# A change to a kernel

A Trainium2 kernel in raw Bass. Each change is traced through the code before it is run; then its result is given, and at the end why.

## The reference

~~~python
import numpy as np
import jax
import jax.numpy as jnp
def _softmax(x, axis=-1):
    return jax.nn.softmax(x, axis=axis)
def _gelu(x):
    return jax.nn.gelu(x, approximate=True)
def _silu(x):
    return jax.nn.silu(x)
def _sigmoid(x):
    return jax.nn.sigmoid(x)
def _layernorm(x, axis=-1, eps=1e-05):
    m = jnp.mean(x, axis=axis, keepdims=True)
    v = jnp.var(x, axis=axis, keepdims=True)
    return (x - m) / jnp.sqrt(v + eps)
def _scatter_add(tgt, idx, src, axis=0):
    return tgt.at[idx].add(src)
def _segment_sum(src, seg, n):
    return jax.ops.segment_sum(src, seg, n)
kernel_name = 'mk_adj_resnorm_d1_adj_r2_46f6d3'
def setup_inputs(seed: int=0):
    np.random.seed(seed)
    _w = jnp.asarray
    def _rec_inputs():
        import jax
        import jax.numpy as jnp
        _gk = jax.random.key(seed)
        x = -0.000929 + 1 * jax.random.normal(jax.random.fold_in(_gk, 1), (8192, 128), jnp.float32)
        _a = jax.random.bernoulli(jax.random.fold_in(_gk, 2), 0.000488281, (8192, 8192))
        _a = jnp.logical_or(_a, jnp.swapaxes(_a, -1, -2))
        _a = jnp.logical_or(_a, jnp.eye(8192, dtype=bool))
        _af = _a.astype(jnp.float32)
        _af = _af * jax.random.uniform(jax.random.fold_in(_gk, 3), (8192, 8192), jnp.float32, 0.05, 1)
        adj = _af
        return (x, adj)
    x, adj = _rec_inputs()
    def _L0_gnn_setup():
        import jax, jax.numpy as jnp
        import numpy as np
        N, IN_F, OUT_F = (4096, 128, 128)
        key = jax.random.key(seed)
        k1, k2, k3 = jax.random.split(key, 3)
        x = jax.random.normal(k1, (N, IN_F), dtype=jnp.float32)
        adj = jax.random.uniform(k2, (N, N), dtype=jnp.float32)
        limit = np.sqrt(6.0 / (IN_F + OUT_F)).astype(np.float32)
        weight = jax.random.uniform(k3, (IN_F, OUT_F), dtype=jnp.float32, minval=-limit, maxval=limit)
        return {'x': x, 'adj': adj, 'weight': weight}
    _L0_gnn_all = _L0_gnn_setup()
    _L0_gnn_in = {k: v for k, v in _L0_gnn_all.items() if k in ('weight',)}
    del _L0_gnn_all
    return {'x': x, 'adj': adj, 'L0_gnn_weight': _L0_gnn_in['weight']}
def reference(x, adj, L0_gnn_weight):
    import jax
    import jax.numpy as jnp
    def _L0_gnn_ref(x, adj, weight):
        import jax, jax.numpy as jnp
        import numpy as np
        N, IN_F, OUT_F = (4096, 128, 128)
        degree = jnp.sum(adj, axis=1)
        d_is = degree ** (-0.5)
        normalized_adj = d_is[:, None] * adj * d_is[None, :]
        support = x @ weight
        out = normalized_adj @ support
        return out
    x = _layernorm(x + _L0_gnn_ref(x, adj, L0_gnn_weight), axis=-1)
    return x
_drawn_inputs = setup_inputs
def setup_inputs(seed=0):
    import zlib
    import numpy as np
    out = dict(_drawn_inputs(seed))
    spreads = {}
    factors = {}
    for name, (base, spread) in spreads.items():
        noise = np.random.default_rng([zlib.crc32(name.encode()), seed]).standard_normal(out[name].shape)
        drawn = base * np.exp(spread * noise) if base else spread * noise
        out[name] = jnp.asarray(drawn.astype(out[name].dtype))
    for name, factor in factors.items():
        out[name] = (out[name] * factor).astype(out[name].dtype)
    return out
~~~

## The kernel

This version passes the check below.

~~~python
from contextlib import ExitStack
import concourse.bass as bass
from concourse import mybir
F32 = mybir.dt.float32
F32R = mybir.dt.float32r
ALU = mybir.AluOpType
ACT = mybir.ActivationFunctionType
AX_X = mybir.AxisListType.X
P = 128
N = 8192
F = 128
B = 4
C = B * P
S = N // C
NEAR = 3
RING = 4
BANKS = 4
FAR_RING = 6
EPS = 1e-5
LOAD_TIME = 0.85
LOAD_LATENCY = 0.55
SUM_TIME = 0.7
SPLIT_TIME = 0.75
SPLIT_SOONER = 1.5
FOLD_LATER = 0.6
KEPT_FIRST, KEPT_STEP = 1, 3
XR = 8
X_ROW = S - 1 - 2 * NEAR
OLD = 12
TAIL = 2
FIRST_SPLIT = 11
SPLIT_AT = {k: [1, 2, 4, 6, 7, 9, 11, 13] for k in range(FIRST_SPLIT, S - 1)}
SPLIT_RING = 2
SPLITS = len(SPLIT_AT[FIRST_SPLIT])
CACHE_AT = [d * (d + 1) // 2 for d in range(NEAR + 1)]
CACHE_SLOTS = CACHE_AT[NEAR] + NEAR + 1
def cached_count(k):
    return 1 + min(NEAR, k)
def stream_count(k):
    return S - cached_count(k)
def stream_before(k):
    return sum(stream_count(t) for t in range(k))
def far_count(r):
    return max(0, S - 1 - NEAR - r)
def kept_count(r):
    return min(NEAR, S - 1 - r) + 1
def is_split(k, pos):
    return k in SPLIT_AT and pos in SPLIT_AT[k]
def split_index(k, pos):
    return B * (SPLITS * (k - FIRST_SPLIT) + SPLIT_AT[FIRST_SPLIT].index(pos))
def split_before(k, pos):
    at = split_index(k, pos) // B - SPLIT_RING
    if at < 0:
        return None
    k = FIRST_SPLIT + at // SPLITS
    return k, SPLIT_AT[k][at % SPLITS]
def split_slot(k, pos):
    return split_index(k, pos) // B % SPLIT_RING
def load_order(k):
    kept = [("kept", d) for d in range(kept_count(k + 1))] if k + 1 < S else []
    far = [("far", n) for n in range(far_count(k + 1))] if k + 1 < S else []
    if k < 0:
        out = []
        while kept or far:
            out += kept[:1] + far[:3]
            kept, far = kept[1:], far[3:]
        return out
    streams = [("stream", m) for m in range(stream_count(k))]
    head = cached_count(k) + 1
    extras = far[:head] + kept + far[head:]
    out, room, extras = streams[:RING] + extras[:head], streams[RING:-TAIL], extras[head:]
    for i, s in enumerate(room):
        out += extras[len(extras) * i // len(room):len(extras) * (i + 1) // len(room)]
        out.append(s)
    return out + streams[-TAIL:]
def vector_order():
    order = []
    loads_end = 0.0
    end = {}
    freed = []
    last_end = 0.0
    scaled_at = 0.0
    def product(k, pos, begin):
        nonlocal last_end
        last_end = max(last_end, begin, scaled_at) + (SPLIT_TIME if is_split(k, pos) else 1)
        end[k, pos] = last_end
        order.append((last_end + FOLD_LATER, "fold", k, pos))
        if is_split(k, pos):
            order.append((last_end - SPLIT_TIME - SPLIT_SOONER, "split", k, pos))
    for k in range(S):
        row_there = last_end
        kept_there = []
        for pos in range(cached_count(k)):
            product(k, pos, last_end)
        for kind, m in load_order(k):
            begin = loads_end
            if kind == "stream" and len(freed) >= RING:
                begin = max(begin, freed[-RING])
            if kind == "kept" and (k, m) in end and k >= m:
                begin = max(begin, end[k, m])
            loads_end = begin + LOAD_TIME
            there = loads_end + LOAD_LATENCY
            if kind == "kept":
                kept_there.append(there)
            if kind == "stream":
                if k + 1 + m < S:
                    order.append((there, "stream", k, m))
                product(k, cached_count(k) + m, there)
                freed.append(last_end)
            else:
                row_there = there
        for d, there in enumerate(kept_there):
            at = max(there, end[k, KEPT_FIRST + KEPT_STEP * d])
            order.append((at, "kept", k + 1, d))
            row_there = max(row_there, at)
        if k + 1 < S:
            at = max(row_there + SUM_TIME, end[k, S - TAIL - 1]) + 0.2
            order.append((at, "degree", k + 1, 0))
            scaled_at = at + 1
    return [work for _, *work in sorted(order, key=lambda work: work[0])]
def gnn_layernorm(nc, adj_t, adj_n, x_t, x_n, weight, out):
    with ExitStack() as ctx:
        def sb(name, shape):
            return ctx.enter_context(nc.sbuf_tensor(name, shape, F32))
        def psum(name, shape):
            return ctx.enter_context(nc.psum_tensor(name, shape, F32))
        def sem(name):
            return ctx.enter_context(nc.semaphore(name))
        stream = sb("stream", [P, RING, B, C])
        cache = sb("cache", [P, CACHE_SLOTS * B * C])
        out_acc = sb("out_acc", [P, N])
        pair_sum = sb("pair_sum", [P, 2, C])
        quad_sum = sb("quad_sum", [P, 2, C])
        row_parts = sb("row_parts", [P, C])
        scaled = sb("scaled", [P, 2, B, F])
        xt = sb("xt", [P, C])
        w_sb = sb("w_sb", [P, F])
        ident = sb("ident", [P, P])
        ones = sb("ones", [P, 1])
        minus_half = sb("minus_half", [P, B])
        far_parts = sb("far_parts", [P, B, S])
        far_sum = sb("far_sum", [P, B])
        degree = sb("degree", [P, B])
        d_is = sb("d_is", [P, S, B])
        stats = sb("stats", [P, 2, B, 6])
        mean_var = sb("mean_var", [P, 2, B, 2])
        var_eps = sb("var_eps", [P, 2, B])
        rstd = sb("rstd", [P, 2, B])
        shift = sb("shift", [P, 2, B])
        row_acc_new = sb("row_acc_new", [P, S - OLD, C])
        with nc.sbuf_tensor("natural", [P, FAR_RING, C], F32) as natural:
            with nc.sbuf_tensor("row_acc_old", [P, OLD, C], F32) as row_acc_old:
                pass
        hi = ctx.enter_context(nc.sbuf_tensor("hi", [P, SPLIT_RING, B, C], F32R))
        lo = ctx.enter_context(nc.sbuf_tensor("lo", [P, SPLIT_RING, B, C], F32R))
        s_hi = ctx.enter_context(nc.sbuf_tensor("s_hi", [P, B, F], F32R))
        s_lo = ctx.enter_context(nc.sbuf_tensor("s_lo", [P, B, F], F32R))
        def row_acc(r):
            return row_acc_old[:, r, :] if r < OLD else row_acc_new[:, r - OLD, :]
        stage = row_acc_new[:, 0:2, :]
        y = row_acc_new[:, 2:4, :].rearrange("p a (b f) -> p a b f", b=B)
        result_at = (CACHE_AT[NEAR] + (X_ROW + 2) % (NEAR + 1)) * B * C
        result = cache[:, result_at:result_at + 2 * B * F]\
            .rearrange("p (a b f) -> p a b f", a=2, b=B)
        x_at = (CACHE_AT[NEAR] + X_ROW % (NEAR + 1)) * B * C
        x_res = cache[:, x_at:x_at + XR * B * F].rearrange("p (a b f) -> p a b f", a=XR, b=B)
        prod = psum("prod", [P, BANKS, C])
        support = psum("support", [P, B, F])
        deg_ps = psum("deg_ps", [P, C])
        turned = psum("turned", [P, 2, B, F])
        stream_loaded = [sem(f"stream_loaded{i}") for i in range(RING)]
        kept_loaded = [sem(f"kept_loaded{i}") for i in range(NEAR + 1)]
        natural_loaded = [sem(f"natural_loaded{i}") for i in range(FAR_RING)]
        weight_loaded = sem("weight_loaded")
        xt_loaded = sem("xt_loaded")
        xres_loaded = [sem(f"xres_loaded{i}") for i in range(XR)]
        consts_ready = sem("consts_ready")
        ident_zero = sem("ident_zero")
        chunk_multiplied = sem("chunk_multiplied")
        chunk_folded = sem("chunk_folded")
        pair_done = sem("pair_done")
        quad_done = sem("quad_done")
        row_added = sem("row_added")
        natural_summed = sem("natural_summed")
        far_reduced = sem("far_reduced")
        row_parts_ready = sem("row_parts_ready")
        hi_ready = sem("hi_ready")
        lo_ready = sem("lo_ready")
        split_multiplied = sem("split_multiplied")
        s_hi_ready = sem("s_hi_ready")
        s_lo_ready = sem("s_lo_ready")
        support_ready = sem("support_ready")
        degree_parts_ready = sem("degree_parts_ready")
        degree_ready = sem("degree_ready")
        d_is_ready = sem("d_is_ready")
        scaled_ready = sem("scaled_ready")
        turned_ready = sem("turned_ready")
        y_ready = sem("y_ready")
        stats_ready = sem("stats_ready")
        mean_ready = sem("mean_ready")
        var_ready = sem("var_ready")
        rstd_ready = sem("rstd_ready")
        shift_ready = sem("shift_ready")
        result_ready = sem("result_ready")
        stored = [sem(f"stored{i}") for i in range(2)]
        def chunk_of(k, pos):
            n = cached_count(k)
            return k - pos if pos < n else (k + 1 + pos - n) % S
        def chunk_in(k, pos):
            if pos < cached_count(k):
                r = k - pos
                at = (CACHE_AT[pos] + r % (pos + 1)) * B * C
                return (cache[:, at:at + B * C].rearrange("p (b c) -> p b c", b=B),
                        kept_loaded[pos], 16 * (r + 1))
            q = stream_before(k) + pos - cached_count(k)
            return stream[:, q % RING, :, :], stream_loaded[q % RING], 16 * (q // RING + 1)
        def wait_split_used(engine, k, pos, b):
            before = split_before(k, pos)
            if before is None:
                return
            if b == B - 1:
                engine.wait_ge(chunk_multiplied, S * before[0] + before[1] + 1)
            else:
                engine.wait_ge(split_multiplied, split_index(*before) // B * (B - 1) + b + 1)
        order = vector_order()
        sums = [("kept", 0, d) for d in range(kept_count(0))]
        sums += [tuple(work) for work in order if work[0] in ("kept", "stream")]
        summed = {work: n for n, work in enumerate(sums)}
        block = ctx.enter_context(nc.Block())
        @block.sync
        def _(sp):
            sp.dma_start(w_sb[:, :], weight).then_inc(weight_loaded, 16)
            def load_xt(r):
                if r > 0:
                    sp.wait_ge(support_ready, r)
                sp.dma_start(xt[:, :], x_t[r]).then_inc(xt_loaded, 16)
            def load_x_res(p):
                if p >= XR:
                    sp.wait_ge(y_ready, B * (p - XR + 1))
                sp.dma_start(x_res[:, p % XR, :, :], x_n[chunk_of(S - 1, p)])\
                    .then_inc(xres_loaded[p % XR], 16)
            far_seen = 0
            load_xt(0)
            for k in range(-1, S):
                if k >= 0 and k + 1 < S:
                    load_xt(k + 1)
                if k == S - 2:
                    sp.wait_ge(chunk_multiplied, S * (X_ROW + 1 + NEAR) + NEAR + 1)
                    for p in range(XR):
                        load_x_res(p)
                for kind, m in load_order(k):
                    if kind == "stream":
                        q = stream_before(k) + m
                        if q >= RING:
                            kk, mm = k, m - RING
                            while mm < 0:
                                kk -= 1
                                mm += stream_count(kk)
                            sp.wait_ge(chunk_multiplied, S * kk + cached_count(kk) + mm + 1)
                            if ("stream", kk, mm) in summed:
                                sp.wait_ge(pair_done, summed["stream", kk, mm] + 1)
                        sp.dma_start(stream[:, q % RING, :, :], adj_t[k, (k + 1 + m) % S])\
                            .then_inc(stream_loaded[q % RING], 16)
                        if k == S - 1 and m >= 3 and XR + m - 3 < S:
                            load_x_res(XR + m - 3)
                    if kind == "kept":
                        r, d = k + 1, m
                        if r - d - 1 >= 0:
                            sp.wait_ge(chunk_multiplied, S * k + d + 1)
                        if r > 0:
                            sp.wait_ge(kept_loaded[d], 16 * r)
                        at = (CACHE_AT[d] + r % (d + 1)) * B * C
                        sp.dma_start(cache[:, at:at + B * C],
                                     adj_t[r + d, r].rearrange("p b c -> p (b c)"))\
                            .then_inc(kept_loaded[d], 16)
                    if kind == "far":
                        r, n = k + 1, m
                        for b in range(B):
                            z = B * far_seen + b
                            if z >= FAR_RING:
                                sp.wait_ge(natural_summed, z - FAR_RING + 1)
                            sp.dma_start(natural[:, z % FAR_RING, :],
                                         adj_n[r, r + NEAR + 1 + n, b])\
                                .then_inc(natural_loaded[z % FAR_RING], 16)
                        far_seen += 1
        @block.gpsimd
        def _(pool):
            nc.gpsimd.memset(ident[:, :], 0.0).then_inc(ident_zero, 1)
            nc.gpsimd.memset(ones[:, :], 1.0).then_inc(consts_ready, 1)
            nc.gpsimd.memset(minus_half[:, :], -0.5).then_inc(consts_ready, 1)
            pool.wait_ge(ident_zero, 1)
            nc.gpsimd.affine_select(out=ident[:, :], in_=ident[:, :], compare_op=ALU.not_equal,
                                    fill=1.0, base=0, pattern=[[-1, P]], channel_multiplier=1)\
                .then_inc(consts_ready, 1)
            pool.wait_ge(consts_ready, 3)
            for r in range(S):
                pool.wait_ge(degree_ready, r + 1)
                nc.gpsimd.tensor_tensor(d_is[:, r, :], degree[:, :], minus_half[:, :], ALU.pow)\
                    .then_inc(d_is_ready, 1)
            for p in range(S):
                pool.wait_ge(var_ready, p + 1)
                if p >= 2:
                    pool.wait_ge(result_ready, B * (p - 1))
                nc.gpsimd.tensor_tensor(rstd[:, p % 2, :], var_eps[:, p % 2, :], minus_half[:, :],
                                        ALU.pow).then_inc(rstd_ready, 1)
        @block.scalar
        def _(act):
            far_seen = [0]
            def sum_far_chunk(r, n):
                if n == 0 and r > 0:
                    act.wait_ge(far_reduced, r)
                for b in range(B):
                    z = B * far_seen[0] + b
                    act.wait_ge(natural_loaded[z % FAR_RING], 16 * (z // FAR_RING + 1))
                    block_in = natural[:, z % FAR_RING, :]
                    nc.scalar.activation(block_in, block_in, ACT.Copy,
                                         accum_out=far_parts[:, b, n:n + 1])\
                        .then_inc(natural_summed, 1)
                far_seen[0] += 1
            def scale_support(r):
                act.wait_ge(support_ready, r + 1)
                act.wait_ge(d_is_ready, r + 1)
                if r >= 2:
                    act.wait_ge(chunk_multiplied, S * (r - 1))
                for b in range(B):
                    nc.scalar.activation(scaled[:, r % 2, b, :], support[:, b, :], ACT.Copy,
                                         scale=d_is[:, r, b:b + 1]).then_inc(scaled_ready, 1)
                if r not in SPLIT_AT:
                    return
                if r > FIRST_SPLIT:
                    act.wait_ge(chunk_multiplied, S * (r - 1) + SPLIT_AT[r - 1][-1] + 1)
                else:
                    act.wait_ge(row_parts_ready, OLD)
                    act.wait_ge(natural_summed, B * sum(far_count(t) for t in range(S)))
                act.wait_ge(scaled_ready, B * (r + 1))
                nc.scalar.activation(s_hi[:, :, :], scaled[:, r % 2, :, :], ACT.Copy)\
                    .then_inc(s_hi_ready, 1)
            def split_high(k, pos):
                if not is_split(k, pos):
                    return
                chunk, loaded, count = chunk_in(k, pos)
                act.wait_ge(loaded, count)
                for b in range(B):
                    z = split_index(k, pos) + b
                    wait_split_used(act, k, pos, b)
                    nc.scalar.activation(hi[:, split_slot(k, pos), b, :], chunk[:, b, :],
                                         ACT.Copy)\
                        .then_inc(hi_ready, 1)
            def normalise(p):
                act.wait_ge(shift_ready, p + 1)
                if p >= 2:
                    act.wait_ge(stored[p % 2], 16 * (p // 2))
                for b in range(B):
                    nc.scalar.activation(result[:, p % 2, b, :], y[:, p % 2, b, :], ACT.Identity,
                                         scale=rstd[:, p % 2, b:b + 1],
                                         bias=shift[:, p % 2, b:b + 1]).then_inc(result_ready, 1)
                act.wait_ge(result_ready, B * (p + 1))
                act.dma_start(out[chunk_of(S - 1, p)], result[:, p % 2, :, :])\
                    .then_inc(stored[p % 2], 16)
            for k in range(-1, S - 1):
                if k >= 0:
                    for pos in range(cached_count(k)):
                        split_high(k, pos)
                for kind, m in load_order(k):
                    if kind == "far":
                        sum_far_chunk(k + 1, m)
                    if kind == "stream":
                        pos = cached_count(k) + m
                        if pos == S - TAIL:
                            scale_support(k + 1)
                        split_high(k, pos)
                if k < 0:
                    scale_support(0)
            LAG = 3
            for p in range(S + LAG):
                if p < S:
                    split_high(S - 1, p)
                if p >= LAG:
                    normalise(p - LAG)
            for i in range(2):
                act.wait_ge(stored[i], 16 * (S // 2))
        @block.tensor
        def _(pe):
            def prepare(r, first=False):
                pe.wait_ge(xt_loaded, 16 * (r + 1))
                if first:
                    pe.wait_ge(weight_loaded, 16)
                    pe.wait_ge(consts_ready, 3)
                else:
                    pe.wait_ge(scaled_ready, B * r)
                for b in range(B):
                    ins = nc.tensor.matmul(support[:, b, :], xt[:, b * P:(b + 1) * P], w_sb[:, :],
                                           start=True, stop=True)
                ins.then_inc(support_ready, 1)
                pe.wait_ge(row_parts_ready, r + 1)
                if not first:
                    pe.wait_ge(degree_ready, r)
                for b in range(B):
                    ins = nc.tensor.matmul(deg_ps[:, b:b + 1], row_parts[:, b * P:(b + 1) * P],
                                           ones[:, :], start=True, stop=True)
                ins.then_inc(degree_parts_ready, 1)
            def multiply(bank, s_k, chunk):
                for b in range(B):
                    ins = nc.tensor.matmul(prod[:, bank, :], s_k[:, b, :], chunk(b),
                                           start=(b == 0), stop=(b == B - 1))
                ins.then_inc(chunk_multiplied, 1)
            def multiply_split(bank, slot, index):
                for b in range(B):
                    pe.wait_ge(lo_ready, index + b + 1)
                    nc.tensor.matmul(prod[:, bank, :], s_hi[:, b, :], hi[:, slot, b, :],
                                     start=(b == 0), stop=False)
                    nc.tensor.matmul(prod[:, bank, :], s_lo[:, b, :], hi[:, slot, b, :],
                                     start=False, stop=False)
                    ins = nc.tensor.matmul(prod[:, bank, :], s_hi[:, b, :], lo[:, slot, b, :],
                                           start=False, stop=(b == B - 1))
                    ins.then_inc(split_multiplied if b < B - 1 else chunk_multiplied, 1)
            def turn(p):
                pe.wait_ge(chunk_folded, S * (S - 1) + p + 1)
                if p >= 2:
                    pe.wait_ge(y_ready, B * (p - 1))
                for b in range(B):
                    ins = nc.tensor.transpose(turned[:, p % 2, b, :],
                                              stage[:, p % 2, b * P:(b + 1) * P], ident[:, :])
                ins.then_inc(turned_ready, 1)
            def step(k, shape_of, last=False):
                pe.wait_ge(scaled_ready, B * (k + 1))
                n = cached_count(shape_of)
                for pos in range(S):
                    if is_split(shape_of, pos):
                        if pos == SPLIT_AT[shape_of][0]:
                            pe.wait_ge(s_lo_ready, k - FIRST_SPLIT + 1)
                    elif pos < n:
                        d = pos
                        r = k - d
                        pe.wait_ge(kept_loaded[d], 16 * (r + 1))
                        at = (CACHE_AT[d] + r % (d + 1)) * (B * C)
                        chunk = lambda b: cache[:, bass.ds(at + b * C, C)]
                    else:
                        q = stream_before(shape_of) + pos - n
                        rounds = q // RING + 1 + (k - shape_of) * (stream_count(shape_of) // RING)
                        pe.wait_ge(stream_loaded[q % RING], 16 * rounds)
                        chunk = lambda b: stream[:, q % RING, b, :]
                    if shape_of > 0 or pos >= BANKS:
                        pe.wait_ge(chunk_folded, S * k + pos + 1 - BANKS)
                    if is_split(shape_of, pos):
                        index = split_index(shape_of, pos) + B * SPLITS * (k - shape_of)
                        multiply_split(pos % BANKS, split_slot(shape_of, pos), index)
                    else:
                        multiply(pos % BANKS, scaled[:, shape_of % 2], chunk)
                    if pos == S - 1 - TAIL and not last:
                        prepare(k + 1)
                    if last and pos >= 1:
                        turn(pos - 1)
            prepare(0, first=True)
            for k in range(NEAR):
                step(k, k)
            with pe.Fori(NEAR, FIRST_SPLIT, 2) as k:
                step(k, NEAR)
                step(k + 1, NEAR + 1)
            with pe.Fori(FIRST_SPLIT, S - 1, 2) as k:
                step(k, FIRST_SPLIT)
                step(k + 1, FIRST_SPLIT + 1)
            step(S - 1, S - 1, last=True)
            turn(S - 1)
        @block.vector
        def _(dve):
            added = [0]
            waiting = []
            def add_row():
                if not waiting:
                    return
                n, r, last = waiting.pop()
                dve.wait_ge(quad_done, n + 1)
                if added[0]:
                    dve.wait_ge(row_added, added[0])
                if last and r > 0:
                    dve.wait_ge(degree_parts_ready, r)
                ins = nc.vector.tensor_tensor(row_parts[:, :] if last else row_acc(r),
                                              row_acc(r), quad_sum[:, n % 2, :], ALU.add)
                ins.then_inc(row_parts_ready if last else row_added, 1)
                if not last:
                    added[0] += 1
            def sum_chunk(n, chunk, r, first, last):
                if n:
                    dve.wait_ge(quad_done, n)
                nc.vector.tensor_tensor(pair_sum[:, :, :], chunk[:, 0:2, :], chunk[:, 2:4, :],
                                        ALU.add).then_inc(pair_done, 1)
                if added[0]:
                    dve.wait_ge(row_added, added[0])
                add_row()
                dve.wait_ge(pair_done, n + 1)
                nc.vector.tensor_tensor(row_acc(r) if first else quad_sum[:, n % 2, :],
                                        pair_sum[:, 0, :], pair_sum[:, 1, :],
                                        ALU.add).then_inc(quad_done, 1)
                if not first:
                    waiting.append((n, r, last))
                if last:
                    add_row()
            def fold(k, pos):
                i = chunk_of(k, pos)
                dve.wait_ge(chunk_multiplied, S * k + pos + 1)
                acc = out_acc[:, i * C:(i + 1) * C]
                if k == 0:
                    ins = nc.vector.tensor_copy(acc, prod[:, pos % BANKS, :])
                else:
                    dve.wait_ge(chunk_folded, S * k + pos - (S - BANKS) + 1)
                    target = acc
                    if k == S - 1:
                        target = stage[:, pos % 2, :]
                        if pos >= 2:
                            dve.wait_ge(turned_ready, pos - 1)
                    ins = nc.vector.tensor_tensor(target, prod[:, pos % BANKS, :], acc, ALU.add)
                ins.then_inc(chunk_folded, 1)
            def split_low(k, pos):
                if pos == SPLIT_AT[k][0]:
                    dve.wait_ge(s_hi_ready, k - FIRST_SPLIT + 1)
                    if k > FIRST_SPLIT:
                        dve.wait_ge(chunk_multiplied, S * (k - 1) + SPLIT_AT[k - 1][-1] + 1)
                    nc.vector.tensor_tensor(s_lo[:, :, :], scaled[:, k % 2, :, :],
                                            s_hi[:, :, :].bitcast(F32), ALU.subtract)\
                        .then_inc(s_lo_ready, 1)
                chunk, loaded, count = chunk_in(k, pos)
                dve.wait_ge(loaded, count)
                for b in range(B):
                    z = split_index(k, pos) + b
                    dve.wait_ge(hi_ready, z + 1)
                    wait_split_used(dve, k, pos, b)
                    slot = split_slot(k, pos)
                    nc.vector.tensor_tensor(lo[:, slot, b, :], chunk[:, b, :],
                                            hi[:, slot, b, :].bitcast(F32), ALU.subtract)\
                        .then_inc(lo_ready, 1)
            def sum_far(r):
                dve.wait_ge(natural_summed, B * sum(far_count(t) for t in range(r + 1)))
                nc.vector.tensor_reduce(far_sum[:, :], far_parts[:, :, 0:far_count(r)], AX_X,
                                        ALU.add).then_inc(far_reduced, 1)
            def finish_degree(r):
                dve.wait_ge(degree_parts_ready, r + 1)
                if r > 0:
                    dve.wait_ge(d_is_ready, r)
                if far_count(r):
                    dve.wait_ge(far_reduced, r + 1)
                    ins = nc.vector.tensor_tensor(degree[:, :], deg_ps[:, 0:B], far_sum[:, :],
                                                  ALU.add)
                else:
                    ins = nc.vector.tensor_copy(degree[:, :], deg_ps[:, 0:B])
                ins.then_inc(degree_ready, 1)
            def sum_kept(r, d):
                dve.wait_ge(kept_loaded[d], 16 * (r + 1))
                at = (CACHE_AT[d] + r % (d + 1)) * B * C
                slot = cache[:, at:at + B * C]\
                    .rearrange("p (b c) -> p b c", b=B)
                sum_chunk(summed["kept", r, d], slot, r, r == 0 and d == 0,
                          d == kept_count(r) - 1)
            def sum_stream(k, m):
                q = stream_before(k) + m
                dve.wait_ge(stream_loaded[q % RING], 16 * (q // RING + 1))
                sum_chunk(summed["stream", k, m], stream[:, q % RING, :, :], k + 1 + m, k == 0,
                          False)
            for d in range(kept_count(0)):
                sum_kept(0, d)
            sum_far(0)
            finish_degree(0)
            last_step = order.index(["fold", S - 1, 0])
            for what, a, b in order[:last_step]:
                if what == "kept":
                    sum_kept(a, b)
                if what == "stream":
                    sum_stream(a, b)
                if what == "fold":
                    fold(a, b)
                if what == "split":
                    split_low(a, b)
                if what == "degree":
                    if far_count(a):
                        sum_far(a)
                    finish_degree(a)
            def residual(p):
                i = chunk_of(S - 1, p)
                dve.wait_ge(turned_ready, p + 1)
                dve.wait_ge(xres_loaded[p % XR], 16 * (p // XR + 1))
                if p >= 2:
                    dve.wait_ge(result_ready, B * (p - 1))
                for b in range(B):
                    nc.vector.scalar_tensor_tensor(
                        out=y[:, p % 2, b, :], in0=turned[:, p % 2, b, :],
                        scalar=d_is[:, i, b:b + 1], in1=x_res[:, p % XR, b, :],
                        op0=ALU.mult, op1=ALU.add).then_inc(y_ready, 1)
                for b in range(B):
                    dve.wait_ge(y_ready, B * p + b + 1)
                    nc.vector.bn_stats(stats[:, p % 2, b, :], y[:, p % 2, b, :])\
                        .then_inc(stats_ready, 1)
                for b in range(B):
                    dve.wait_ge(stats_ready, B * p + b + 1)
                    nc.vector.bn_aggr(mean_var[:, p % 2, b, :], stats[:, p % 2, b, :])\
                        .then_inc(mean_ready, 1)
                dve.wait_ge(mean_ready, B * (p + 1))
                nc.vector.tensor_scalar(var_eps[:, p % 2, :], mean_var[:, p % 2, :, 1], EPS, None,
                                        ALU.add).then_inc(var_ready, 1)
            def shift_mean(p):
                dve.wait_ge(rstd_ready, p + 1)
                nc.vector.scalar_tensor_tensor(
                    out=shift[:, p % 2, :], in0=mean_var[:, p % 2, :, 0], scalar=-1.0,
                    in1=rstd[:, p % 2, :], op0=ALU.mult, op1=ALU.mult).then_inc(shift_ready, 1)
            for p in range(S):
                fold(S - 1, p)
                if p >= 1:
                    residual(p - 1)
                    shift_mean(p - 1)
            residual(S - 1)
            shift_mean(S - 1)
def kernel(x, adj, L0_gnn_weight):
    import numpy as np
    import concourse.bacc as bacc
    from concourse.bass_utils import run_bass_kernel_spmd
    x, adj = np.asarray(x), np.asarray(adj)
    blocks = adj.reshape(S, B, P, S, B, P)
    arrays = {
        "adj_t": np.ascontiguousarray(blocks.transpose(3, 0, 5, 4, 1, 2)).reshape(S, S, P, B, C),
        "adj_n": np.ascontiguousarray(blocks.transpose(0, 3, 1, 2, 4, 5)).reshape(S, S, B, P, C),
        "x_t": np.ascontiguousarray(x.reshape(S, C, F).transpose(0, 2, 1)),
        "x_n": np.ascontiguousarray(x.reshape(S, B, P, F).transpose(0, 2, 1, 3)),
        "weight": np.ascontiguousarray(L0_gnn_weight),
    }
    nc = bacc.Bacc("TRN2", target_bir_lowering=False, num_devices=1)
    aps = {name: nc.dram_tensor(name, a.shape, F32, kind="ExternalInput").ap()
           for name, a in arrays.items()}
    out = nc.dram_tensor("out", (S, P, B, F), F32, kind="ExternalOutput").ap()
    gnn_layernorm(nc, out=out, **aps)
    got = run_bass_kernel_spmd(nc, [arrays], core_ids=[0]).results[0]["out"]
    return np.ascontiguousarray(got.transpose(0, 2, 1, 3)).reshape(N, F)
~~~

## The check

Each version is built for the chip and then run in the instruction-level simulator with its race detector on. The run must end, and the outputs must be finite and agree with the reference within bounds. A version can fail by a data race, a semaphore race, a deadlock, NaN or inf, wrong values, a read of memory that it has not written, or a refusal by the build. The simulator fills memory that was never written with NaN and refuses most reads of bytes that still belong to an earlier tile.

## Change 1, to the kernel above

~~~diff
--- before.py
+++ after.py
@@ -29,7 +29,8 @@
 OLD = 12
 TAIL = 2
 FIRST_SPLIT = 11
-SPLIT_AT = {k: [1, 2, 4, 6, 7, 9, 11, 13] for k in range(FIRST_SPLIT, S - 1)}
+SPLIT_AT = {k: (2, 4, 6, 7, 8, 9, 10, 11, 12, 13) for k in range(FIRST_SPLIT, S - 1)}
+SPLIT_AT[S - 1] = (2, 5, 7, 9, 11, 13)
 SPLIT_RING = 2
 SPLITS = len(SPLIT_AT[FIRST_SPLIT])
 CACHE_AT = [d * (d + 1) // 2 for d in range(NEAR + 1)]
@@ -47,7 +48,7 @@
 def is_split(k, pos):
     return k in SPLIT_AT and pos in SPLIT_AT[k]
 def split_index(k, pos):
-    return B * (SPLITS * (k - FIRST_SPLIT) + SPLIT_AT[FIRST_SPLIT].index(pos))
+    return B * (SPLITS * (k - FIRST_SPLIT) + SPLIT_AT[k].index(pos))
 def split_before(k, pos):
     at = split_index(k, pos) // B - SPLIT_RING
     if at < 0:
@@ -601,11 +602,16 @@
                 nc.vector.scalar_tensor_tensor(
                     out=shift[:, p % 2, :], in0=mean_var[:, p % 2, :, 0], scalar=-1.0,
                     in1=rstd[:, p % 2, :], op0=ALU.mult, op1=ALU.mult).then_inc(shift_ready, 1)
-            for p in range(S):
-                fold(S - 1, p)
+            for what, k, p in order[last_step:]:
+                if what == "split":
+                    split_low(k, p)
+                    continue
+                fold(k, p)
+                if p >= 2:
+                    shift_mean(p - 2)
                 if p >= 1:
                     residual(p - 1)
-                    shift_mean(p - 1)
+            shift_mean(S - 2)
             residual(S - 1)
             shift_mean(S - 1)
 def kernel(x, adj, L0_gnn_weight):
~~~

### Trace

1. The hunks, in order.
 - `SPLIT_AT` for k = 11..14 becomes ten positions (2, 4, 6..13), and a new row `SPLIT_AT[S - 1]` has six (2, 5, 7, 9, 11, 13). This touches `hi`, `lo`, `s_hi`, `s_lo`, the semaphores `hi_ready`, `lo_ready`, `split_multiplied`, `s_hi_ready`, `s_lo_ready`, and the sorted list from `vector_order`.
 - `split_index` looks the position up in row k instead of row 11.
 - The vector tail now walks `order[last_step:]`, can issue `split_low`, and moves `shift_mean` one fold later, before `residual`.

2. Index arithmetic. S = 16 and `SPLITS` = 10. Indices for k = 11 run 0, 4, ..., 36; for k = 15 they run 160, 164, ..., 180. `split_before(15, 2)` gives at = 38, so k = 14 and `SPLIT_AT[14][8]` = 12, the split two earlier. For (15, 13), at = 43 gives `SPLIT_AT[15][3]` = 9, also right. Only the last row is shorter than 10, so `at // SPLITS` never misplaces a row.

3. Does the rolled tensor loop still match? It uses shapes 11 and 12 for k = 11..14, with `index = split_index(shape_of, pos) + B * SPLITS * (k - shape_of)`. At k = 13, pos 2 that is 0 + 4·10·2 = 80, and `split_index(13, 2)` = 80. The slot is `// B % 2`; a row has 10 splits, an even number, so the baked slot holds for every trip. Step 15 is unrolled with its own shape: index 160, slot 0 for pos 2. `lo_ready` reaches 184 in total, which matches 46 splits of four.

4. `s_hi` at r = 15: now `r in SPLIT_AT` is true, so the scalar engine also waits `chunk_multiplied` for 16·14 + 13 + 1 = 238, then for `scaled_ready` 64. It does so at step 14, pos 14. The tensor engine completes chunk 13 of step 14 before `prepare(15)`, so 238 is reached without needing `s_hi` for 15. `s_lo_ready` is awaited at 15 − 11 + 1 = 5, and five rows produce it. These waits close.

5. Overlay memory. `hi`, `lo`, `s_hi` and `s_lo` keep their sizes, and their first writes still follow `row_parts_ready` at `OLD` and the full `natural_summed` count, both awaited in `scale_support(11)`. Position 3 is not split, so the cache slots reused for `x_res` and `result` keep their last readers on the tensor engine, through `chunk_multiplied`. For pos 2 in rows 11..14, the kept load into its slot waits `chunk_multiplied` at S·k + 3, and that chunk follows `lo_ready`, which follows `hi_ready`; its split reads are covered.

6. Does the dense run 6..13 stall rows 11..14? `split_low(k, pos)` needs the split two back multiplied, which needs `chunk_folded` six positions back. The list places the split at end[pos] − 2.25 and that fold at end[pos − 6] + 0.6; six products of at least 0.75 separate the ends by 4.5. The fold comes first. The first split, at pos 2, comes no earlier than at + 1.5, after `degree` at time at. No cycle in these rows.

7. Now row 15 on the vector engine, with real times. Are loads limiting the modelled ends there? `load_order(15)` holds only 12 streams, the first four prefetched once the last chunks of step 14 free their slots. A later load is there about 1.4 to 1.5 after the chunk four back, while four products take about 3.5. The ends therefore step by 1 for a plain chunk and 0.75 for a split. With end[0] = 0: end[1] = 1, end[2] = 1.75, end[3] = 2.75, end[4] = 3.75, end[5] = 4.5, end[6] = 5.5, end[7] = 6.25.

8. Folds lie at end + 0.6: 0.6, 1.6, 2.35, 3.35, 4.35, 5.1 for pos 0..5. Splits lie at end − 2.25: pos 2 at −0.5, pos 5 at 2.25, pos 7 at 4.0. The issue order is split 2, fold 0, fold 1, split 5, fold 2, fold 3, split 7, fold 4, and so on. Split 2 falls before `last_step` and runs in the first loop; the others run in the new tail loop.

9. What must the scalar engine do before `split_high(15, 5)`? Its tail is `if p < S: split_high(S - 1, p)` then `if p >= LAG: normalise(p - LAG)` with `LAG = 3`. So p = 3 issues `normalise(0)`, p = 4 issues `normalise(1)`, and only p = 5 issues the `hi` writes for pos 5. `normalise(0)` begins with `act.wait_ge(shift_ready, p + 1)`, that is 1, and `normalise(1)` with 2. The Trainium skill states that the scalar and vector queues are strict FIFO, so neither engine can step past a blocked wait.

10. Where is `shift_mean(0)` issued? `fold(k, p)` followed by `if p >= 2: shift_mean(p - 2)` puts `shift_mean(0)` after fold 2 and `shift_mean(1)` after fold 3. Split 5 stands before fold 2. Inside it, `dve.wait_ge(hi_ready, z + 1)` with z = 164 asks for 165. The scalar engine has given 160 for rows 11..14 plus 4 for (15, 2), which is 164, and then stands at `normalise(0)`.

11. The cycle: the vector engine waits `hi_ready` 165; the scalar engine waits `shift_ready` 1 before producing it; `shift_ready` 1 comes from an instruction behind the vector engine's wait. No other engine increments either semaphore.

12. The margin between split 5 (2.25) and fold 2 (2.35) is only 0.1. Does the finding rest on it? If split 5 fell after fold 2, `normalise(1)` would still need `shift_mean(1)` behind fold 3 at 3.35. A split at p needs `normalise(p - 4)`, hence fold p − 2, while the model sorts split p before it unless the two ends differ by 2.85; here they differ by 1.75 for 5, 7, 9, 11 and 13. The block holds without the thin margin.

13. Remaining places. `order[last_step:]` holds only row-15 folds and splits, since `stream`, `kept` and `degree` for row 15 sort earlier. `shift_mean(S - 2)` after the loop completes the sequence. `rstd` and `mean_var` halves are guarded through `result_ready` in `residual`. Nothing there fails sooner.

14. Weighing: indices, slots and overlays hold, and no unordered access is found before step 15. The row-15 splits are interleaved with normalisation in opposite orders on two in-order engines, a cycle on every schedule. The forecast is that the run stops in the last step with the vector engine on `hi_ready` and the scalar engine on `shift_ready`.

Verdict before the run: it deadlocks (chance of passing: 4 in 100).

### Result

The version deadlocked.

~~~text
DeadlockException: Deadlock detected!
simulate(): machine quiescent with 10 timeline(s) still parked — deadlock:
  Core 0: ACT waits for DVE, DVE waits for ACT.
  The program has branches, so an instruction said to be still to come may never run.
  Core 0: ACT is stuck at I-2612 (Activation, kernel.py:355): shift_ready (Sem150) is 0 and must be >= 1. DVE I-7659 (TensorScalarPtr, kernel.py:602) would add 1, but comes 10 instructions after I-7643, where DVE is stuck; 15 more instructions would add to it.
  Core 0: DVE is stuck at I-7643 (EventSemaphore, just before kernel.py:530): hi_ready (Sem134) is 164 and must be >= 165. ACT I-2627 (Activation, kernel.py:347) would add 1, but comes 11 instructions after I-2612, where ACT is stuck; 19 more instructions would add to it.
  Core 0: SP is stuck at I-1370 (DMACopy, kernel.py:263): chunk_multiplied (Sem126) is 244 and must be >= 245. PE I-4519 (Matmult, kernel.py:405) would add 1, but comes 9 instructions after I-4509, where PE is stuck; 11 more instructions would add to it.
  Core 0: PL is stuck at I-1444 (TensorTensor, kernel.py:305): var_ready (Sem148) is 1 and must be >= 2. DVE I-7683 (TensorSc
~~~

## Trying a fix

Steps 9 to 11 found it. ACT, kernel.py:355, holds `shift_ready` 0 against 1 in `normalise(0)`; DVE, before kernel.py:530, holds `hi_ready` 164 against 165 in `split_low(15, 5)`. A repair must place `split_high(15, 5)` before `normalise(0)`; `LAG` does this for every split.

~~~diff
--- before.py
+++ after.py
@@ -373,5 +373,5 @@
                 if k < 0:
                     scale_support(0)
-            LAG = 3
+            LAG = 5
             for p in range(S + LAG):
                 if p < S:
~~~

Before `split_high(15, p)` ACT now runs `normalise` only through p - 6, whose `shift_mean` follows fold p - 4, ahead of split p. The new risk is late results: `residual(q)` needs `normalise(q - 2)`, now behind `split_high(15, q + 3)`. That needs at most chunk q - 1 multiplied, while fold q + 1 is already issued. Ring waits remain. The untested rest of row 15 keeps some doubt. Chance of passing: 89 in 100.

The patched version passed the check.

The run confirms that `LAG = 5` ends the deadlock with the row-15 splits kept; the patched version was not run on a chip. It cures the fault: each `normalise` through `normalise(10)` now stands behind two more `split_high` calls, and `normalise(11)` behind one more. "A repair must place" is too strong: this split's wait could also be freed by issuing `split_low(15, 5)` later, behind `shift_mean(1)`, which follows fold 3. Moving only `shift_mean(0)` ahead of the split would not do, since `normalise(1)` also stands before `split_high(15, 5)` with `LAG = 3`. Neither was tried.

## Why change 1 failed

The rule is a wait cycle between two queues that cannot step past a blocked instruction; the Trainium skill gives the vector and scalar queues as strict FIFO. Before change 1 the same `split_high(S - 1, p)` loop with `LAG = 3` was harmless, because row 15 was not in `SPLIT_AT`. A chip would hang too (not run): the skill names unsatisfiable semaphore waits as a cause of hangs.

The trace in hindsight. The forecast was right, and steps 9 to 11 decided it. The recount agrees: 46 splits give 184 increments of `hi_ready`, and the message's 19 more after 165 also end at 184. Step 12's doubt over the 0.1 margin is settled: `var_ready` had reached 1 while `shift_ready` was still 0, so `residual(0)` had run and `shift_mean(0)` had not. Rows 11 to 14 stand unchanged in the patched version, which passed; that supports step 6's finding of no cycle there.

To carry over. When a change makes a previously empty branch live in a loop on one in-order engine, write out the issue order of both engines that exchange semaphores and check that no wait's increment lies behind a wait on the other side whose own increment lies behind the first wait.
